# A change to a kernel

A Trainium2 kernel in raw Bass. Each change is traced through the code before it is run; then its result is given, and at the end why.

## The inputs

The reference program's inputs, by name, type and shape:

~~~text
L0_attn_x: float32 [2, 2048, 256]
L0_attn_qkv_w: float32 [768, 256]
L0_attn_qkv_b: float32 [768]
L0_attn_out_w: float32 [256, 256]
L0_attn_out_b: float32 [256]
L0_ffn_router_w0: float32 [256, 32]
L0_ffn_wg0: float32 [32, 256, 128]
L0_ffn_wu0: float32 [32, 256, 128]
L0_ffn_wd0: float32 [32, 128, 256]
L0_ffn_router_w1: float32 [256, 32]
L0_ffn_wg1: float32 [32, 256, 128]
L0_ffn_wu1: float32 [32, 256, 128]
L0_ffn_wd1: float32 [32, 128, 256]
L1_attn_Wq: float32 [256, 256]
L1_attn_Wk: float32 [256, 256]
L1_attn_Wv: float32 [256, 256]
L1_attn_Wb: float32 [256, 16]
L1_attn_Wg: float32 [256, 16]
L1_attn_Wo: float32 [256, 256]
L1_attn_bo: float32 [256]
L1_attn_ln1_g: float32 [256]
L1_attn_ln1_b: float32 [256]
L1_attn_ln2_g: float32 [256]
L1_attn_ln2_b: float32 [256]
L1_attn_w1: float32 [256, 1024]
L1_attn_b1: float32 [1024]
L1_attn_w2: float32 [1024, 256]
L1_attn_b2: float32 [256]
L1_ffn_norm_g: float32 [256]
L1_ffn_norm_b: float32 [256]
L1_ffn_slot_g: float32 [256]
L1_ffn_slot_b: float32 [256]
L1_ffn_scale: float32 [1]
L1_ffn_slot_embeds: float32 [16, 64, 256]
L1_ffn_Wg: float32 [16, 256, 512]
L1_ffn_bg: float32 [16, 512]
L1_ffn_Wu: float32 [16, 256, 512]
L1_ffn_bu: float32 [16, 512]
L1_ffn_Wd: float32 [16, 512, 256]
L1_ffn_bd: float32 [16, 256]
~~~

## The kernel

This version passes the check below. Parts that the changes do not touch are left out, as marked.

~~~python
from contextlib import ExitStack
import numpy as np
import concourse.bass as bass
from concourse import mybir
F32 = mybir.dt.float32
BF16 = mybir.dt.bfloat16
I32 = mybir.dt.int32
U32 = mybir.dt.uint32
ALU = mybir.AluOpType
ACT = mybir.ActivationFunctionType
X = mybir.AxisListType.X
P = 128
D = 256
KD = D // P
B = 2
S = 2048
T = B * S
NT = T // P
ST = S // P
H = 16
HD = D // H
EPS = 1e-5
class Steps:
    def __init__(self, sem, per=1, ahead=2):
        self.sem, self.per, self.ahead = sem, per, ahead
    def prime(self, eng):
        eng.sem_inc(self.sem, self.per * self.ahead)
    def at(self, t, j=None):
        return t * self.per + (self.ahead * self.per + (self.per if j is None else j))
    def before(self, t, back=None):
        back = self.ahead if back is None else back
        return t * self.per + (self.ahead - back + 1) * self.per
class Transfers:
    def __init__(self, sems, per=1, soft=False):
        self.sems, self.per, self.primed, self.ring = sems, per, 0 if soft else 32, len(sems)
    def prime(self, eng):
        for s in self.sems:
            eng.sem_inc(s, 32 * self.per)
    def at(self, t, p):
        step = 32 // self.ring
        return t * (step * self.per) + (self.primed + 32 - step * p) * self.per
# ... lines 42 to 45 left out
    def before(self, t, p):
        step = 32 // self.ring
        return t * (step * self.per) + (32 - step * p) * self.per
def hold(eng, gate):
    eng.sem_inc(gate, 1)
# ... lines 51 to 65 left out
class Semaphores:
# ... lines 67 to 72 left out
    def take(self, name, soft=False):
        if soft:
            return self.lasting.enter_context(self.nc.semaphore(name))
# ... lines 76 to 80 left out
            def _(sp):
                for sem in self.taken:
                    sp.sem_clear(sem)
        self.ctx.close()
        self.taken = []
class Phase:
    def __init__(self, nc, name, sems):
        self.nc, self.name, self.sems, self.ctx = nc, name, sems, ExitStack()
# ... lines 89 to 93 left out
    def sb(self, name, shape, dt=F32):
        return self.ctx.enter_context(self.nc.sbuf_tensor(f"{self.name}_{name}", shape, dt))
    def ps(self, name, shape, dt=F32):
        return self.ctx.enter_context(self.nc.psum_tensor(f"{self.name}_{name}", shape, dt))
    def sem(self, name, soft=False):
        return self.sems.take(f"{self.name}_{name}", soft)
    def steps(self, name, per=1, ahead=2):
        return Steps(self.sem(name), per, ahead)
    def transfers(self, name, per=1, soft=False, ring=2):
        return Transfers([self.sem(f"{name}{p}", soft) for p in range(ring)], per, soft)
# ... lines 104 to 111 left out
        def _(pool):
            pool.memset(ident[:, :], 0.0).then_inc(zeroed, 1)
            pool.wait_ge(zeroed, 1)
            pool.affine_select(out=ident[:, :], in_=ident[:, :], compare_op=ALU.not_equal, fill=1.0,
                               base=0, pattern=[[-1, P]], channel_multiplier=1).then_inc(made, 1)
            pool.wait_ge(made, 1)
GT = 4
GP = GT * P
# ... lines 120 to 141 left out
    both = np.stack([lay(cos), lay(sin)], axis=1)
# ... lines 143 to 166 left out
        gate = ph.sem("gate")
# ... lines 168 to 181 left out
        block = ph.block()
        @block.sync
        def _(sp):
            x_landed.prime(sp)
            sp.dma_start(w_in[:, :, :], qkv_w.rearrange("(c p) d -> p c d", p=P)).then_inc(w_in_landed, 16)
            sp.dma_start(bias[:, :], row_broadcast(qkv_b)).then_inc(consts_in, 16)
            sp.dma_start(rope_sb[:, :, :, :], rope).then_inc(consts_in, 16)
            def load(t, p):
                sp.wait_ge(norm.sem, norm.before(t))
                hold(sp, gate)
                sp.dma_start(x_in[:, p, :, :], x[bass.ds(t * GP, GP), :].rearrange("(n q) c -> q n c", q=P)).then_inc(x_landed.sems[p], 32)
            staged(sp, N, load)
# ... lines 194 to 289 left out
def phase_attention(nc, sems, qk_sb, v_sb, o_sb, ident, ident_bf, zeros, slots_x, slots_y, zeroed):
    PARTS = 3
    PAIRS = 6 * HD
# ... lines 293 to 306 stand in the diff
    UI = ITEMS // CH
    QI = UI // GS
    LEAD = 6
    with Phase(nc, "att", sems) as ph:
        k_stack = ph.sb("k_stack", [P, 2, ST, ROWS], BF16)
        q_stack = ph.sb("q_stack", [P, 2, ST, PAIRS], BF16)
# ... lines 313 to 319 stand in the diff
        sums = ph.sb("sums", [P, NT, H])
        maxes = ph.sb("maxes", [P, 2, ST, CH])
# ... lines 322 to 329 stand in the diff
        set_up = ph.sem("set_up")
# ... lines 331 to 333 left out
        gate = ph.sem("gate")
        turned = ph.steps("turned", KINDS)
        kept = ph.steps("kept", KINDS)
        max_scores = ph.steps("max_scores", ITEMS)
        reduced = ph.steps("reduced", ITEMS)
        max_found = ph.steps("max_found", CH)
# ... lines 340 to 347 stand in the diff
        o_summed = ph.steps("o_summed", CH)
        o_out = ph.steps("o_out", 2 * CH)
        divided = ph.sem("divided")
        block = ph.block()
        def heads(step):
# ... lines 353 to 357 left out
            def rounds(eng):
# ... lines 359 to 362 left out
                    head(h * 2 + 1, h, 1, 2)
# ... lines 364 to 369 stand in the diff
            return (n, p, c + 1) if c + 1 < CH else (n + 1, 1 - p, 0)
        def item(n, p, j, q):
            i = QI * (j + LEAD) + q
            return (n, p, i) if i < ITEMS else (n + 1, 1 - p, i - ITEMS)
        @block.sync
        def _(sp):
            zero_slots(nc, sp, zeros, slots_x, slots_y, zeroed)
            sp.wait_ge(zeroed, 16 * ZEROINGS)
# ... lines 378 to 470 left out
        def _(pe):
# ... lines 472 to 498 left out
            def first_pass(n, p, i):
                tile, c = divmod(i, CH)
                if i == 0:
# ... lines 502 to 530 stand in the diff
                c, g = divmod(j, GS)
                def seek(q):
# ... lines 533 to 542 stand in the diff
                    turn_output(*previous(n, c))
# ... lines 544 to 551 left out
                if g == 3 and (c + 1 < CH or left >= 1):
# ... lines 553 to 565 stand in the diff
                turn_keys(0, 0, g)
# ... lines 567 to 576 left out
        def _(act):
# ... lines 578 to 590 left out
            def keep_output(n, chunk):
                act.wait_ge(pv.sem, pv.at(n, (chunk + 1) * GS))
                act.wait_ge(o_turned.sem, o_turned.at(n, chunk))
                nc.scalar.copy(o_t[:, :], ps_o[:, :]).then_inc(o_kept.sem, 1)
# ... lines 595 to 605 stand in the diff
# ... lines 606 to 622 left out
        def _(v):
# ... lines 624 to 627 left out
            v.memset(k_stack[:, 1, :, PAIRS:ROWS], 1.0).then_inc(set_up, 1)
            v.memset(v_h[:, :, :, HD:VW], 0.0).then_inc(set_up, 1)
            v.wait_ge(set_up, 3)
            v.memset(v_h[:, :, :, HD:HD + 1], 1.0).then_inc(set_up, 1)
# ... lines 632 to 638 stand in the diff
                v.wait_ge(reduced.sem, reduced.at(n, (c + 1) * UI))
                v.wait_ge(max_split.sem, max_split.at(n, 4 * (c - 1)))
                v.tensor_reduce(neg_max[:, c % 2, :], maxes[:, p, c * WT:(c + 1) * WT, :], X, ALU.max,
                                negate=True).then_inc(max_found.sem, 1)
# ... lines 643 to 691 left out
        ps_x = [ph.ps(f"ps_x{k}", [P, GP]) for k in range(KD)]
        ps_y = ph.ps("ps_y", [P, GT, D])
        ps_l = [ph.ps(f"ps_l{i}", [P, GT, 2 * GE]) for i in range(2)]
        gate = ph.sem("gate")
# ... lines 696 to 713 left out
        block = ph.block()
# ... lines 715 to 842 left out
        both = ph.sb("both", [P, NT, GE], BF16)
        before = ph.sb("before", [P, NT + 1, GE], BF16)
# ... lines 845 to 865 left out
        block = ph.block()
# ... lines 867 to 957 left out
        def _(act):
            act.wait_ge(step, n["shifted"])
            nc.scalar.activation(work[:, :, :, :], work[:, :, :, :], ACT.Exp).then_inc(exped, 1)
            nc.scalar.activation(gap[:, :, :, :], gap[:, :, :, :], ACT.Exp).then_inc(exped, 1)
# ... lines 962 to 992 left out
    rows = slots_x.shape[0]
# ... lines 994 to 1019 left out
        gate = ph.sem("gate")
# ... lines 1021 to 1031 left out
        stored = ph.transfers("stored")
        block = ph.block()
# ... lines 1034 to 1058 left out
        def _(pool):
            if g == 0:
                for to in range(G):
                    scatter_tokens(pool, to, xn_sb, pos, slots_x, scattered[to])
                pool.wait_ge(scattered[G - 1], 16 * SCATTERS)
# ... lines 1064 to 1113 left out
        def _(v):
            for s in (h_ready, h_t_ready):
                s.prime(v)
            def multiply(t, p):
                v.wait_ge(silu.sem, silu.at(t))
                v.tensor_tensor(h[:, p % 2, :], gs[:, p % 2, :], ps_g[p % 2][:, HID:2 * HID], ALU.mult).then_inc(h_ready.sem, 1)
            def keep_h(t, p):
                v.wait_ge(h_turned.sem, h_turned.at(t))
                v.tensor_copy(h_t[:, p % 2, :], ps_h[p % 2][:, 0:P]).then_inc(h_t_ready.sem, 1)
            staged(v, N, multiply, keep_h, unroll=2 * GT)
PW = 3 * D + 2 * H
# ... lines 1125 to 1154 left out
        gate = ph.sem("gate")
# ... lines 1156 to 1176 left out
        stored = ph.transfers("stored")
        block = ph.block()
# ... lines 1179 to 1338 left out
CL = 16
NC = T // CL
NCB = S // CL
# ... lines 1342 to 1348 stand in the diff
        qk_in = ph.sb("qk_in", [P, 2, 2 * D])
        k_t = ph.sb("k_t", [P, 2, KD, P])
# ... lines 1351 to 1356 stand in the diff
        set_up = ph.sem("set_up")
        landed = ph.transfers("landed")
        turned = ph.steps("turned")
        kept = ph.steps("kept", 3)
        grams = ph.steps("grams", 2)
# ... lines 1362 to 1367 stand in the diff
        @block.sync
# ... lines 1369 to 1374 stand in the diff
                sp.dma_start(qk_in[:, p, :], proj[bass.ds(t * P, P), 0:2 * D]).then_inc(landed.sems[p], 32)
            def store(t, p):
                sp.wait_ge(selected.sem, selected.at(t))
# ... lines 1378 to 1385 stand in the diff
                s.prime(pe)
            def turn(t, p):
                pe.wait_ge(landed.sems[p], landed.at(t, p))
# ... lines 1389 to 1423 left out
        def _(v):
# ... lines 1425 to 1431 left out
            def select(t, p):
                v.wait_ge(stored.sems[p], stored.before(t, p))
                for pair in range(2):
                    got = ps_g[pair][:, :, 0:256].rearrange("q r (x i) -> q r x i", i=32)
# ... lines 1436 to 1438 left out
                    for i in range(2):
                        v.scalar_tensor_tensor(out[:, p, pair, i], got[:, i, :, CL:2 * CL], halves[:, 1:2], tmp[:, pair, i],
                                               ALU.mult, ALU.add).then_inc(selected.sem, 1)
# ... lines 1442 to 1472 stand in the diff
            return x[r // 2 * S:(r // 2 + 1) * S]
        @block.sync
# ... lines 1475 to 1498 stand in the diff
                    load(r + 1)
# ... lines 1500 to 1564 stand in the diff
                v.memset(t_t[:, :, t, :, t], 1.0).then_inc(t_clear, 1)
# ... lines 1566 to 1581 stand in the diff
    with Phase(nc, "mix", sems) as ph:
        pr = ph.sb("pr", [P, LOADS, PW])
        tp_in = ph.sb("tp_in", [P, LOADS, 2 * H, CL])
        fac_in = ph.sb("fac_in", [P, LOADS, 2, H])
        ends = ph.sb("ends", [P, B, H])
        ends_wide = ph.sb("ends_wide", [P, B, H, HD])
        b_gam = ph.sb("b_gam", [P, 2, H])
# ... lines 1589 to 1596 stand in the diff
        ps_e = ph.ps("ps_e", [P, GP])
        gate = ph.sem("gate")
# ... lines 1599 to 1602 left out
        landed = ph.transfers("landed", 3, ring=LOADS)
        wide_t = ph.steps("wide_t", 2, LOADS)
        wide_p = ph.steps("wide_p", 2, LOADS)
        kv_scaled = ph.steps("kv_scaled", 3, LOADS)
# ... lines 1607 to 1617 stand in the diff
# ... lines 1618 to 1621 left out
        def _(sp):
# ... lines 1623 to 1626 left out
            def load(t, p):
# ... lines 1628 to 1635 left out
                sp.dma_start(pr[:, p, :], proj[bass.ds(t * P, P), :]).then_inc(landed.sems[p], 32)
                sp.dma_start(tp_in[:, p].rearrange("q x t -> q (x t)"),
                             t_p[bass.ds(t * P, P)].rearrange("n a r x -> n (a r x)")).then_inc(landed.sems[p], 32)
# ... lines 1639 to 1654 stand in the diff
            qk_scaled.prime(pool)
            pool.wait_ge(ends_in, 16)
            pool.tensor_copy(ends_wide[:, :, :, :], ends[:, :, :].unsqueeze(3).to_broadcast([P, B, H, HD])).then_inc(ends_wid, 1)
            def wide_of(x):
                return x.unsqueeze(2).to_broadcast([P, H, HD])
            def third(p, i):
                return pr[:, p, i * D:(i + 1) * D].rearrange("q (h d) -> q h d", h=H)
            def scale_kv(t, p):
                beta = pr[:, p, 3 * D:3 * D + H]
# ... lines 1664 to 1670 left out
                pool.tensor_tensor(k_v[:, p % 2, :, 0, :], third(p, 1), wide_of(b_gam[:, p % 2, :]), ALU.mult).then_inc(kv_scaled.sem, 1)
            def scale_qk(t, p):
# ... lines 1673 to 1681 stand in the diff
            for s in (firsts, seconds, turned):
                s.prime(pe)
            pe.wait_ge(ends_wid, 1)
            for i in range(B):
                for half in range(KD):
                    c = (i * KD + half) * P
                    mm = pe.transpose(ps_e[:, c:c + P], ends_wide[:, i, half * HALF:(half + 1) * HALF, :].rearrange("q h d -> q (h d)"), ident[:, :])
            mm.then_inc(ends_turned, 1)
            def first(t, p):
                pe.wait_ge(wide_t.sem, wide_t.at(t))
                pe.wait_ge(kv_scaled.sem, kv_scaled.at(t))
                pe.wait_ge(x_kept.sem, x_kept.before(t))
                hold(pe, gate)
                for h in range(H):
                    for r in range(4):
                        own = slice(32 * r, 32 * r + 32)
                        mm = pe.matmul(ps_x[p % 2][own, 32 * h:32 * h + 32], wide[own, p % 2, place(h), :, :].rearrange("q a t -> q (a t)"),
                                       k_v[own, p % 2, h, :, :].rearrange("q a d -> q (a d)"), start=True, stop=True, skip_group_check=True)
                mm.then_inc(firsts.sem, 1)
            def second(t, p):
# ... lines 1702 to 1705 left out
                for h in range(H):
                    for r in range(4):
                        own = slice(32 * r, 32 * r + 32)
                        mm = pe.matmul(ps_y[p % 2][own, 32 * h:32 * h + 32], wide[own, p % 2, H + place(h), :, :].rearrange("q a t -> q (a t)"),
# ... lines 1710 to 1719 stand in the diff
            staged(pe, NT, first, second, turn)
        @block.scalar
        def _(act):
# ... lines 1723 to 1727 left out
            def widen_t(t, p):
                act.wait_ge(landed.sems[p], landed.at(t, p))
                act.wait_ge(firsts.sem, firsts.before(t))
                widen(p, slice(0, H), wide_t)
            def keep_x(t, p):
# ... lines 1733 to 1739 stand in the diff
# ... lines 1740 to 1750 left out
# ... lines 1751 to 1765 stand in the diff
    SETS = B * KD
    with Phase(nc, "chain", sems) as ph:
# ... lines 1768 to 1777 left out
        gate = ph.sem("gate")
        cleared = ph.sem("cleared")
# ... lines 1780 to 1787 left out
        stored = ph.transfers("stored", SETS)
        block = ph.block()
# ... lines 1790 to 1792 left out
        def _(sp):
# ... lines 1794 to 1796 left out
            def load(t, p):
# ... lines 1798 to 1800 left out
                for s in range(SETS):
                    b, half = divmod(s, KD)
                    sp.dma_start(k_in[32 * s:32 * s + CL, p, :, :],
                                 k_end.rearrange("(n t) x -> n t x", t=CL)[bass.ds(t * CB + b * NCB, CB)][:, :, half * P:(half + 1) * P].rearrange("n t x -> t n x")).then_inc(k_landed.sems[p], 32)
            def store(t, p):
# ... lines 1806 to 1808 left out
                for s in range(SETS):
                    b, half = divmod(s, KD)
# ... lines 1811 to 1917 left out
        rows = ph.sb("rows", [P, 4, D])
# ... lines 1919 to 1938 left out
        gate = ph.sem("gate")
# ... lines 1940 to 1964 left out
        block = ph.block()
# ... lines 1966 to 2136 left out
        rows = ph.sb("rows", [P, 2, D])
# ... lines 2138 to 2144 left out
        ps = [ph.ps(f"ps{i}", [P, KD, GP]) for i in range(2)]
        ps_b = ph.ps("ps_b", [P, P])
        gate = ph.sem("gate")
# ... lines 2148 to 2157 left out
        block = ph.block()
        HALVES = JT // GT
        @block.sync
        def _(sp):
            sp.dma_start(se[:, :, :, :].rearrange("q a n c -> q (a n) c"),
                         slot_embeds.rearrange("e s d -> (e s) d").rearrange("(n p) c -> p n c", p=P)).then_inc(consts_in, 16)
            sp.dma_start(rows[:, 0, :], row_broadcast(slot_g)).then_inc(consts_in, 16)
            sp.dma_start(rows[:, 1, :], row_broadcast(slot_b)).then_inc(consts_in, 16)
            sp.dma_start(scale_col[:, :], row_broadcast(scale)).then_inc(consts_in, 16)
            for i, vec in enumerate((bg, bu)):
                sp.dma_start(bias_rows[i * SE * FT:(i + 1) * SE * FT, :], vec.rearrange("e (f p) -> (e f) p", p=P)).then_inc(consts_in, 16)
        @block.scalar
        def _(act):
            fetched.prime(act)
            def fetch(t, p):
                act.wait_ge(turned.sem, turned.before(t))
                hold(act, gate)
                nc.scalar.copy(flat(xs[:, p]), flat(xf_sb[:, bass.ds(t * GT, GT), :])).then_inc(fetched.sem, 1)
            staged(act, N, fetch)
# ... lines 2177 to 2244 left out
        ps = [ph.ps(f"ps{i}", [P, GP]) for i in range(TB)]
        ps_r = [ph.ps(f"ps_r{i}", [P, GP]) for i in range(2)]
        gate = ph.sem("gate")
# ... lines 2248 to 2251 left out
        sums = ph.steps("sums")
# ... lines 2253 to 2256 left out
        stored = ph.transfers("stored", TB)
        block = ph.block()
# ... lines 2259 to 2264 left out
        def _(sp):
            stored.prime(sp)
            def store(t, p, b):
                for i in range(TB):
                    sp.wait_ge(kept.sem, kept.at(t, i + 1))
                    hold(sp, gate)
                    sp.dma_start(logits_t[b * TB + i, bass.ds(t - b * JT, 1), :, :].rearrange("a q c -> q (a c)"),
                                 logit[:, p, i, :]).then_inc(stored.sems[p], 32)
            per_sequence(sp, store)
# ... lines 2274 to 2357 left out
        ps_s = ph.ps("ps_s", [P, KD, NS])
        gate = ph.sem("gate")
# ... lines 2360 to 2365 left out
        sums = ph.steps("sums")
# ... lines 2367 to 2369 left out
        block = ph.block()
# ... lines 2371 to 2451 left out
RING = 4
def load_soft_expert(sp, t, p, buffers, weights, landed):
    for dst, src in zip(buffers, weights):
# ... lines 2455 to 2467 left out
        gate = ph.sem("gate")
# ... lines 2469 to 2475 left out
        block = ph.block()
# ... lines 2477 to 2489 left out
        def _(pool):
            fetched.prime(pool)
            def fetch(t, p):
                pool.wait_ge(hiddens.sem, hiddens.before(t))
                hold(pool, gate)
                pool.tensor_copy(cols[:, p, :, :], bias_cols[:, :, bass.ds(t, 1), :].rearrange("q i a f -> q i (a f)")).then_inc(fetched.sem, 1)
            staged(pool, SE, fetch)
# ... lines 2497 to 2565 left out
        gate = ph.sem("gate")
# ... lines 2567 to 2574 left out
        stored = ph.transfers("stored")
        block = ph.block()
# ... lines 2577 to 2594 left out
        def _(pool):
            widened.prime(pool)
            def widen(t, p):
                pool.wait_ge(spread.sem, spread.before(t))
                hold(pool, gate)
                pool.tensor_copy(wide[:, p, :, :], token_neg_max[:, bass.ds(t * GT, GT)].unsqueeze(2).to_broadcast([P, GT, P])).then_inc(widened.sem, 1)
            staged(pool, N, widen)
# ... lines 2602 to 2657 left out
def two_layers(nc, t, out):
    scratch = {}
    for name, shape in (("slots_x", [G * (SLOTS + P), D]), ("slots_y", [G * (SLOTS + P), D]), ("proj", [T, PW]),
                        ("gram", [T, 2 * H * CL]), ("t_p", [T, 2, 2, LW]), ("factors", [T, 2, H]),
                        ("u_o", [T, 2, D]), ("k_end", [T, D]), ("delta_out", [T, D]), ("logits_t", [NT // GT, JT, P, GP])):
        scratch[name] = nc.dram_tensor(name, shape, F32, kind="Internal").ap()
    slots_x, slots_y, proj, gram, t_p, factors, u_o, k_end, delta_out, logits_t = scratch.values()
# ... lines 2665 to 2668 left out
    with ExitStack() as sems, ExitStack() as whole:
        def held(ctx, name, shape, dt=F32):
            return ctx.enter_context(nc.sbuf_tensor(name, shape, dt))
# ... lines 2672 to 2674 left out
        ident = held(whole, "ident", [P, P])
        ident_bf = held(whole, "ident_bf", [P, P], BF16)
        layer = sems.enter_context(Semaphores(nc, sems))
# ... lines 2678 to 2687 left out
                def _(v):
                    v.tensor_copy(ident_bf[:, :], ident[:, :]).then_inc(set_up, 1)
                    v.memset(zeros[:, :], 0.0).then_inc(set_up, 1)
                    v.wait_ge(set_up, 2)
# ... lines 2692 to 2701 left out
                def _(sp):
                    load_gate_up(sp, w_gu, *experts[0][:2], w_landed[0])
# ... lines 2704 to 2714 left out
        phase_combine(nc, layer, x_sb, z_sb, weight, pos, slots_y, attn1("Wq", "Wk", "Wv"), attn1("Wb", "Wg"),
                      *attn1("ln1_g", "ln1_b"), proj, ident)
# ... lines 2717 to 2724 stand in the diff
            layer.clear()
            phase_chain(nc, layer, w_q, gam_col, halves, u_o, k_end, delta_out, ident)
# ... lines 2727 to 2736 left out
        with ExitStack() as ctx:
# ... lines 2738 to 2740 left out
            landed = Transfers([layer.take(f"soft_landed{p}") for p in range(RING)], 3, soft=True)
            with nc.Block() as block:
                @block.sync
                def _(sp):
                    for e in range(RING):
                        load_soft_expert(sp, e, e, buffers, weights, landed)
# ... lines 2747 to 2771 left out
~~~

## The check

Each version is built for the chip and then run in the instruction-level simulator with its race detector on. The run must end, and the outputs must be finite and agree with the reference within bounds. A version can fail by a data race, a semaphore race, a deadlock, NaN or inf, wrong values, a read of memory that it has not written, or a refusal by the build. The simulator fills memory that was never written with NaN and refuses most reads of bytes that still belong to an earlier tile. The race detector takes semaphore waits and drains, with what follows from them, as order. Queue order serves between TensorE's matmuls and transposes, except in the row-tile case below; on another engine it does not order a compute instruction's write after an earlier compute instruction's read, whatever the distance. It also counts as data races, when nothing orders them, two engines on one PSUM bank and 32-partition quadrant, reads included; two matmuls from different row tiles of one tiling mode into one bank and quadrant; and two Pool instructions in which different Q7 cores both read or both write the same 16 partitions, the cores being counted from each operand's start partition. A wait on an engine's compute instruction covers its earlier compute instructions. Most reads of SBUF or PSUM bytes last written under another tensor's name are refused, padding included.

## Change 1, to the kernel above

~~~diff
--- before.py
+++ after.py
@@ -293,14 +293,14 @@
     ROWS = PAIRS + PARTS
     W = 512
     CH = S // W
-    NH = 2
+    BANKS = 3
     GK = 4
     VW = 32
     STEPS = S // W * (ST // GK)
     GS = ST // GK
     WT = W // P
     TG = 1024 // P
-    RING = 4
+    RING = 2
     SCALE = float(HD) ** -0.5
     KINDS = 4
     ITEMS = ST * CH
@@ -313,7 +313,7 @@
         rest = ph.sb("rest", [P, 2, ST, HD])
         k_t = ph.sb("k_t", [P, 2, S], BF16)
         q_t = ph.sb("q_t", [P, 2, S], BF16)
-        prob = ph.sb("prob", [P, RING, 2, W])
+        prob = ph.sb("prob", [P, RING * GK, W])
         v_h = ph.sb("v_h", [P, 2, ST, VW])
         o_t = ph.sb("o_t", [P, W])
         o_sum = ph.sb("o_sum", [P, 2, WT, HD + 1])
@@ -322,8 +322,8 @@
         neg_max = ph.sb("neg_max", [P, 2, WT])
         max_rest = ph.sb("max_rest", [P, 2, WT])
         max_parts = ph.sb("max_parts", [P, 2, WT, 4], BF16)
-        ps_m = [ph.ps(f"ps_m{i}", [P, W]) for i in range(2)]
-        ps_s = [ph.ps(f"ps_s{i}", [P, 2 * W]) for i in range(NH)]
+        ps_m = [ph.ps(f"ps_m{i}", [P, W]) for i in range(BANKS)]
+        ps_s = [ph.ps(f"ps_s{i}", [P, W]) for i in range(BANKS)]
         ps_o = ph.ps("ps_o", [P, W])
         ps_tro = ph.ps("ps_tr", [P, W])
         ps_tr = ps_tro[:, :].bitcast(BF16)
@@ -340,8 +340,8 @@
         max_split = ph.steps("max_split", 4 * CH)
         max_turned = ph.steps("max_turned", CH)
         max_kept = ph.steps("max_kept", CH)
-        scores = ph.steps("scores", STEPS * NH)
-        expd = ph.steps("expd", STEPS * NH)
+        scores = ph.steps("scores", ITEMS)
+        expd = ph.steps("expd", ITEMS)
         pv = ph.steps("pv", STEPS)
         o_kept = ph.steps("o_kept", CH)
         o_turned = ph.steps("o_turned", CH)
@@ -364,6 +364,13 @@
                 head(2 * H - 2, H - 1, 0, 1)
                 head(2 * H - 1, H - 1, 1, 0)
             return rounds
+        def bank(p, i):
+            return (i + p) % BANKS
+        def freed(p, i):
+            before = i - BANKS
+            if before < 0:
+                before = max(k for k in range(ITEMS - BANKS, ITEMS) if bank(1 - p, k) == bank(p, i)) - ITEMS
+            return before + 1
         def previous(n, c):
             return (n, c - 1) if c else (n - 1, CH - 1)
         def following(n, p, c):
@@ -502,29 +509,28 @@
                     pe.wait_ge(kept.sem, kept.at(n, 3))
                 if i == ITEMS // 2:
                     pe.wait_ge(kept.sem, kept.at(n, 4))
-                pe.wait_ge(reduced.sem, reduced.at(n, i - 1))
-                pe.matmul(ps_m[i % 2][:, :], q_t[0:PAIRS, p, tile * P:(tile + 1) * P],
+                pe.wait_ge(reduced.sem, reduced.at(n, freed(p, i)))
+                pe.matmul(ps_m[bank(p, i)][:, :], q_t[0:PAIRS, p, tile * P:(tile + 1) * P],
                           k_t[0:PAIRS, p, c * W:(c + 1) * W], start=True, stop=True).then_inc(max_scores.sem, 1)
-            def score(n, p, j, half):
+            def score(n, p, j, q):
                 chunk, group = divmod(j, GS)
-                if group == 0 and half == 0:
+                i = j * GK + q
+                if group == 0 and q == 0:
                     pe.wait_ge(max_kept.sem, max_kept.at(n, chunk + 1))
-                pe.wait_ge(expd.sem, expd.at(n, j * NH + half - NH + 1))
-                for i in range(2):
-                    tile = group * GK + half * 2 + i
-                    mm = pe.matmul(ps_s[half][:, i * W:(i + 1) * W], k_t[0:ROWS, p, tile * P:(tile + 1) * P],
-                                   q_t[0:ROWS, p, chunk * W:(chunk + 1) * W], start=True, stop=True)
-                mm.then_inc(scores.sem, 1)
+                pe.wait_ge(expd.sem, expd.at(n, freed(p, i)))
+                tile = group * GK + q
+                pe.matmul(ps_s[bank(p, i)][:, :], k_t[0:ROWS, p, tile * P:(tile + 1) * P],
+                          q_t[0:ROWS, p, chunk * W:(chunk + 1) * W], start=True, stop=True).then_inc(scores.sem, 1)
             def against_v(n, p, j):
                 chunk, group = divmod(j, GS)
                 if j == 0:
                     pe.wait_ge(v_copied.sem, v_copied.at(n))
                 if group == 0:
                     pe.wait_ge(o_kept.sem, o_kept.at(n, chunk))
-                pe.wait_ge(expd.sem, expd.at(n, j * NH + NH))
+                pe.wait_ge(expd.sem, expd.at(n, (j + 1) * GK))
                 for i in range(GK):
                     mm = pe.matmul(ps_o[i * VW:(i + 1) * VW, :], v_h[:, p, group * GK + i, :],
-                                   prob[:, (j * NH + i // 2) % RING, i % 2, :],
+                                   prob[:, (j * GK + i) % (RING * GK), :],
                                    start=(group == 0), stop=(group == GS - 1), skip_group_check=True)
                 mm.then_inc(pv.sem, 1)
             def step(n, h, p, j, left, first):
@@ -533,10 +539,11 @@
                     m, pm, i = item(n, p, j, q)
                     if left >= (1 if j + LEAD >= STEPS else 0):
                         first_pass(m, pm, i)
-                for half in range(NH):
+                for q in range(GK):
                     if left >= 0:
-                        score(n, p, j, half)
-                    seek(half)
+                        score(n, p, j, q)
+                    if q < QI - 1:
+                        seek(q)
                 if g == 1 and not (first and c == 0):
                     if left >= 0:
                         pe.wait_ge(max_kept.sem, max_kept.at(n, c + 1))
@@ -553,13 +560,12 @@
                     if left >= 1 and (c + 1 < CH or left >= 2):
                         pe.wait_ge(kept.sem, kept.at(n + 1, c + 2))
                     turn_max(*following(n, p, c))
-                seek(2)
                 if j:
                     if left >= 0:
                         against_v(n, p, j - 1)
                 elif not first:
                     against_v(n - 1, 1 - p, STEPS - 1)
-                seek(3)
+                seek(QI - 1)
             turn_queries(0, 0, 0)
             for g in range(2):
                 pe.wait_ge(kept.sem, kept.at(0, g + 1))
@@ -595,11 +601,10 @@
             def step(n, h, p, j, left, first):
                 c, g = divmod(j, GS)
                 if left >= 0:
-                    for half in range(NH):
-                        i = j * NH + half
+                    for i in range(j * GK, (j + 1) * GK):
                         act.wait_ge(scores.sem, scores.at(n, i + 1))
-                        act.wait_ge(pv.sem, pv.at(n, j - RING // NH + 1))
-                        nc.scalar.activation(prob[:, i % RING, :, :].rearrange("q a w -> q (a w)"), ps_s[half][:, :],
+                        act.wait_ge(pv.sem, pv.at(n, j - RING + 1))
+                        nc.scalar.activation(prob[:, i % (RING * GK), :], ps_s[bank(p, i)][:, :],
                                              ACT.Exp, scale=SCALE).then_inc(expd.sem, 1)
                 if g == 0 and not (first and c == 0):
                     keep_output(*previous(n, c))
@@ -632,7 +637,7 @@
             def reduce(n, p, i):
                 tile, c = divmod(i, CH)
                 v.wait_ge(max_scores.sem, max_scores.at(n, i + 1))
-                v.tensor_reduce(maxes[:, p, tile, c:c + 1], ps_m[i % 2][:, :], X, ALU.max).then_inc(reduced.sem, 1)
+                v.tensor_reduce(maxes[:, p, tile, c:c + 1], ps_m[bank(p, i)][:, :], X, ALU.max).then_inc(reduced.sem, 1)
                 if i % UI == UI - 1:
                     find_max(n, p, i // UI)
             def find_max(n, p, c):
@@ -1342,7 +1347,7 @@
 HR = H // 2
 LW = HR * CL
 CPT = P // CL
-def phase_gram(nc, sems, proj, gram, halves, ident):
+def phase_gram(nc, sems, proj, gram, factors, decay, gains, halves, ident):
     HC = P // 32
     with Phase(nc, "gram", sems) as ph:
         by_block = ph.sb("by_block", [P, CPT])
@@ -1351,6 +1356,11 @@
         rhs = ph.sb("rhs", [P, 2, 2 * KD, HC, 2, 32])
         tmp = ph.sb("tmp", [P, 2, 2, 8, CL])
         out = ph.sb("out", [P, 2, 2, 2, 8, CL])
+        bg = ph.sb("bg", [P, B, CL, 2 * H])
+        beta = ph.sb("beta", [P, 2, HR, CL])
+        g = ph.sb("g", [P, 2, HR, CL])
+        gam = ph.sb("gam", [P, HR, CL])
+        fac = ph.sb("fac", [P, B, CL, 2, H])
         ps_t = [ph.ps(f"ps_t{i}", [P, 2 * KD, P]) for i in range(2)]
         ps_g = [ph.ps(f"ps_g{i}", [P, 2, GP]) for i in range(2)]
         gate = ph.sem("gate")
@@ -1362,6 +1372,13 @@
         halved = ph.steps("halved", 2)
         selected = ph.steps("selected", 4)
         stored = ph.transfers("stored")
+        bg_in = ph.sem("bg_in")
+        cleared = ph.sem("cleared")
+        gates = ph.steps("gates", 4)
+        decays = ph.steps("decays", 2 * (CL - 1))
+        decayed = ph.steps("decayed", 2)
+        facs = ph.steps("facs", 4)
+        fac_out = ph.sem("fac_out")
         block = ph.block()
         def idle(t, p):
             pass
@@ -1369,6 +1386,8 @@
         def _(sp):
             for s in (landed, stored):
                 s.prime(sp)
+            for b in range(B):
+                sp.dma_start(bg[:, b, :, :], proj[b * S:(b + 1) * S, 3 * D:PW].rearrange("(n t) c -> n t c", t=CL)).then_inc(bg_in, 16)
             def load(t, p):
                 sp.wait_ge(turned.sem, turned.before(t))
                 hold(sp, gate)
@@ -1378,8 +1397,57 @@
                 hold(sp, gate)
                 sp.dma_start(gram[bass.ds(t * P, P), :], out[:, p].rearrange("q a b x i -> q (a b x i)")).then_inc(stored.sems[p], 32)
             staged(sp, NT, load, idle, store)
+            for b in range(B):
+                sp.wait_ge(facs.sem, facs.at(2 * b + 1))
+                sp.dma_start(factors[b * S:(b + 1) * S].rearrange("(n t) a h -> n (t a h)", t=CL),
+                             fac[:, b].rearrange("q t a h -> q (t a h)")).then_inc(fac_out, 16)
             for t in (NT - 2, NT - 1):
                 sp.wait_ge(stored.sems[t % 2], stored.at(t, t % 2))
+            sp.wait_ge(fac_out, 16 * B)
+        @block.gpsimd
+        def _(pool):
+            for s in (gates, decays, decayed, facs):
+                s.prime(pool)
+            pool.memset(decay[:, :, :, :, :], 0.0).then_inc(cleared, 1)
+            pool.memset(gains[:, :, :, :, :], 0.0).then_inc(cleared, 1)
+            pool.wait_ge(cleared, 2)
+            for t in range(CL):
+                pool.memset(decay[:, :, t, :, t], 1.0).then_inc(cleared, 1)
+                pool.memset(gains[:, :, t, :, t], 1.0).then_inc(cleared, 1)
+            pool.wait_ge(bg_in, 16 * B)
+            pool.wait_ge(cleared, 2 + 2 * CL)
+            for r in range(2 * B):
+                b, p = divmod(r, 2)
+                pool.wait_ge(decayed.sem, decayed.before(r))
+                for i in range(2):
+                    own = slice(4 * i, 4 * i + 4)
+                    pool.tensor_copy(g[:, p, own, :].rearrange("q (f e) t -> q f e t", f=2),
+                                     by_head(bg[:, b, :, H:2 * H], p, i)).then_inc(gates.sem, 1)
+                    pool.tensor_copy(beta[:, p, own, :].rearrange("q (f e) t -> q f e t", f=2),
+                                     by_head(bg[:, b, :, 0:H], p, i)).then_inc(gates.sem, 1)
+                pool.wait_ge(gates.sem, gates.at(r))
+                for t in range(1, CL):
+                    if t > 1:
+                        pool.wait_ge(decays.sem, decays.at(r, 2 * (t - 1)))
+                    pool.tensor_tensor(decay[:, r, 0:t, :, t], decay[:, r, 0:t, :, t - 1],
+                                       g[:, p, :, t].unsqueeze(1).to_broadcast([P, t, HR]), ALU.mult).then_inc(decays.sem, 1)
+                    pool.tensor_tensor(gains[:, r, t, :, 0:t], gains[:, r, t - 1, :, 0:t],
+                                       g[:, p, :, t].unsqueeze(2).to_broadcast([P, HR, t]), ALU.mult).then_inc(decays.sem, 1)
+                pool.wait_ge(decays.sem, decays.at(r))
+                pool.wait_ge(facs.sem, facs.before(r, 1))
+                pool.tensor_tensor(gam[:, :, :], decay[:, r, 0, :, :], g[:, p, :, 0:1].to_broadcast([P, HR, CL]),
+                                   ALU.mult).then_inc(decayed.sem, 1)
+                pool.tensor_tensor(gains[:, r, :, :, :], gains[:, r, :, :, :],
+                                   beta[:, p, :, :].rearrange("q h t -> q t h").unsqueeze(3).to_broadcast([P, CL, HR, CL]),
+                                   ALU.mult).then_inc(decayed.sem, 1)
+                pool.wait_ge(decayed.sem, decayed.at(r))
+                for i in range(2):
+                    own = slice(4 * i, 4 * i + 4)
+                    pool.tensor_copy(by_head(fac[:, b, :, 0, :], p, i),
+                                     gam[:, own, :].rearrange("q (f e) t -> q f e t", f=2)).then_inc(facs.sem, 1)
+                    pool.tensor_copy(by_head(fac[:, b, :, 1, :], p, i),
+                                     decay[:, r, :, own, CL - 1].rearrange("q t (f e) -> q f e t", f=2)).then_inc(facs.sem, 1)
+            pool.wait_ge(facs.sem, facs.at(2 * B - 1))
         @block.tensor
         def _(pe):
             for s in (turned, grams):
@@ -1442,31 +1510,16 @@
             staged(v, NT, select)
 def by_head(x, pair, i):
     return x.rearrange("q t (f r s e) -> q t f r s e", f=2, r=2, s=2)[:, :, :, pair, i, :].rearrange("q t f e -> q f e t")
-def phase_lanes(nc, sems, proj, gram, t_p, factors):
+def phase_lanes(nc, sems, gram, decay, gains, t_p):
     ROUNDS = 2 * B
     with Phase(nc, "lanes", sems) as ph:
-        bg = ph.sb("bg", [P, B, CL, 2 * H])
         g_in = ph.sb("g_in", [P, 2, CL, 2, 2, LW // 2])
-        neg_b = ph.sb("neg_b", [P, 2, HR, CL])
-        g = ph.sb("g", [P, 2, HR, CL])
-        decay = ph.sb("decay", [P, 2, CL, HR, CL])
-        gam = ph.sb("gam", [P, 2, HR, CL])
-        a_neg = ph.sb("a_neg", [P, 2, CL, HR, CL])
         prod = ph.sb("prod", [P, (CL - 1) * HR * (CL - 1)])
         t_t = ph.sb("t_t", [P, 2, CL, HR, CL])
-        p_t = ph.sb("p_t", [P, 2, CL, HR, CL])
-        fac = ph.sb("fac", [P, B, CL, 2, H])
-        bg_in = ph.sem("bg_in")
-        decay_clear = ph.sem("decay_clear")
         t_clear = ph.sem("t_clear")
         landed = ph.transfers("landed")
-        gates = ph.steps("gates", 4)
-        decays = ph.steps("decays", CL)
-        a_negs = ph.steps("a_negs", 2)
-        p_ts = ph.steps("p_ts")
+        sums = ph.steps("sums", 2)
         t_ts = ph.steps("t_ts", 2 * (CL - 1))
-        facs = ph.steps("facs", 4)
-        fac_out = ph.sem("fac_out")
         stored = ph.transfers("stored", 2)
         block = ph.block()
         def rows(x, r):
@@ -1475,24 +1528,18 @@
         def _(sp):
             for s in (landed, stored):
                 s.prime(sp)
-            for b in range(B):
-                sp.dma_start(bg[:, b, :, :], proj[b * S:(b + 1) * S, 3 * D:PW].rearrange("(n t) c -> n t c", t=CL)).then_inc(bg_in, 16)
             def load(r):
                 p = r % 2
-                sp.wait_ge(p_ts.sem, p_ts.before(r))
+                sp.wait_ge(sums.sem, sums.before(r))
                 sp.dma_start(g_in[:, p].rearrange("q t r a x -> q t (r a x)"),
                              rows(gram, r).rearrange("(n t) c -> n t c", t=CL)[:, :, p * 2 * LW:(p + 1) * 2 * LW]).then_inc(landed.sems[p], 32)
             def store(r):
                 p = r % 2
                 dst = rows(t_p, r).rearrange("(n t) a r x -> n t a r x", t=CL)
-                sp.wait_ge(p_ts.sem, p_ts.at(r))
-                sp.dma_start(dst[:, :, 1, p, :], p_t[:, p].rearrange("q j h t -> q j (h t)")).then_inc(stored.sems[p], 32)
+                sp.wait_ge(sums.sem, sums.at(r))
+                sp.dma_start(dst[:, :, 1, p, :], decay[:, r].rearrange("q j h t -> q j (h t)")).then_inc(stored.sems[p], 32)
                 sp.wait_ge(t_ts.sem, t_ts.at(r))
                 sp.dma_start(dst[:, :, 0, p, :], t_t[:, p].rearrange("q j h t -> q j (h t)")).then_inc(stored.sems[p], 32)
-                if p:
-                    sp.wait_ge(facs.sem, facs.at(r))
-                    sp.dma_start(rows(factors, r).rearrange("(n t) a h -> n (t a h)", t=CL),
-                                 fac[:, r // 2].rearrange("q t a h -> q (t a h)")).then_inc(fac_out, 16)
             load(0)
             for r in range(ROUNDS):
                 if r + 1 < ROUNDS:
@@ -1500,65 +1547,10 @@
                 store(r)
             for r in (ROUNDS - 2, ROUNDS - 1):
                 sp.wait_ge(stored.sems[r % 2], stored.at(r, r % 2))
-            sp.wait_ge(fac_out, 16 * B)
-        @block.scalar
-        def _(act):
-            for s in (gates, facs):
-                s.prime(act)
-            act.wait_ge(bg_in, 16 * B)
-            for r in range(ROUNDS):
-                b, p = divmod(r, 2)
-                act.wait_ge(decays.sem, decays.before(r))
-                act.wait_ge(a_negs.sem, a_negs.before(r))
-                for i in range(2):
-                    own = slice(4 * i, 4 * i + 4)
-                    nc.scalar.copy(g[:, p, own, :].rearrange("q (f e) t -> q f e t", f=2),
-                                   by_head(bg[:, b, :, H:2 * H], p, i)).then_inc(gates.sem, 1)
-                    nc.scalar.mul(neg_b[:, p, own, :].rearrange("q (f e) t -> q f e t", f=2),
-                                  by_head(bg[:, b, :, 0:H], p, i), -1.0).then_inc(gates.sem, 1)
-                act.wait_ge(decays.sem, decays.at(r))
-                for i in range(2):
-                    own = slice(4 * i, 4 * i + 4)
-                    nc.scalar.copy(by_head(fac[:, b, :, 0, :], p, i),
-                                   gam[:, p, own, :].rearrange("q (f e) t -> q f e t", f=2)).then_inc(facs.sem, 1)
-                    nc.scalar.copy(by_head(fac[:, b, :, 1, :], p, i),
-                                   decay[:, p, :, own, CL - 1].rearrange("q t (f e) -> q f e t", f=2)).then_inc(facs.sem, 1)
-        @block.gpsimd
-        def _(pool):
-            for s in (decays, a_negs, p_ts):
-                s.prime(pool)
-            pool.memset(decay[:, :, :, :, :], 0.0).then_inc(decay_clear, 1)
-            pool.wait_ge(decay_clear, 1)
-            for t in range(CL):
-                pool.memset(decay[:, :, t, :, t], 1.0).then_inc(decay_clear, 1)
-            pool.wait_ge(decay_clear, 1 + CL)
-            for r in range(ROUNDS):
-                p = r % 2
-                pool.wait_ge(gates.sem, gates.at(r))
-                pool.wait_ge(facs.sem, facs.before(r))
-                for t in range(1, CL):
-                    if t > 1:
-                        pool.wait_ge(decays.sem, decays.at(r, t - 1))
-                    pool.tensor_tensor(decay[:, p, 0:t, :, t], decay[:, p, 0:t, :, t - 1],
-                                       g[:, p, :, t].unsqueeze(1).to_broadcast([P, t, HR]), ALU.mult).then_inc(decays.sem, 1)
-                pool.wait_ge(decays.sem, decays.at(r, CL - 1))
-                pool.tensor_tensor(gam[:, p, :, :], decay[:, p, 0, :, :], g[:, p, :, 0:1].to_broadcast([P, HR, CL]),
-                                   ALU.mult).then_inc(decays.sem, 1)
-                two = decay[:, p].rearrange("q j (r h) t -> q j r (h t)", r=2)
-                pool.wait_ge(landed.sems[p], landed.at(r, p))
-                pool.wait_ge(t_ts.sem, t_ts.before(r))
-                pool.tensor_tensor(a_neg[:, p].rearrange("q j (r h) t -> q j r (h t)", r=2), g_in[:, p, :, :, 0, :], two,
-                                   ALU.mult).then_inc(a_negs.sem, 1)
-                pool.wait_ge(a_negs.sem, a_negs.at(r, 1))
-                flat_a = a_neg[:, p].rearrange("q j h t -> q j (h t)")
-                pool.tensor_tensor(flat_a, flat_a, neg_b[:, p].rearrange("q h t -> q (h t)").unsqueeze(1).to_broadcast([P, CL, LW]),
-                                   ALU.mult).then_inc(a_negs.sem, 1)
-                pool.wait_ge(stored.sems[p], stored.before(r, p))
-                pool.tensor_tensor(p_t[:, p].rearrange("q j (r h) t -> q j r (h t)", r=2), g_in[:, p, :, :, 1, :], two,
-                                   ALU.mult).then_inc(p_ts.sem, 1)
         @block.vector
         def _(v):
             t_ts.prime(v)
+            sums.prime(v)
             v.memset(t_t[:, :, :, :, :], 0.0).then_inc(t_clear, 1)
             v.wait_ge(t_clear, 1)
             for t in range(CL):
@@ -1566,16 +1558,19 @@
             v.wait_ge(t_clear, 1 + CL)
             for r in range(ROUNDS):
                 p = r % 2
-                v.wait_ge(a_negs.sem, a_negs.at(r))
+                v.wait_ge(landed.sems[p], landed.at(r, p))
                 v.wait_ge(stored.sems[p], stored.before(r, p))
+                for a, scale in ((0, gains), (1, decay)):
+                    two = scale[:, r].rearrange("q j (r h) t -> q j r (h t)", r=2)
+                    v.tensor_tensor(two, g_in[:, p, :, :, a, :], two, ALU.mult).then_inc(sums.sem, 1)
+                v.wait_ge(sums.sem, sums.at(r))
                 for t in range(1, CL):
                     v.wait_ge(t_ts.sem, t_ts.at(r, 2 * (t - 1)))
                     terms = prod[:, 0:t * HR * t].rearrange("q (i h j) -> q i h j", i=t, h=HR)
-                    v.tensor_tensor(terms, t_t[:, p, 0:t, :, 0:t],
-                                    a_neg[:, p, 0:t, :, t].rearrange("q j h -> q h j").unsqueeze(1).to_broadcast([P, t, HR, t]),
+                    v.tensor_tensor(terms, t_t[:, p, 0:t, :, 0:t], gains[:, r, t, :, 0:t].unsqueeze(1).to_broadcast([P, t, HR, t]),
                                     ALU.mult).then_inc(t_ts.sem, 1)
                     v.wait_ge(t_ts.sem, t_ts.at(r, 2 * t - 1))
-                    v.tensor_reduce(t_t[:, p, 0:t, :, t], terms, X, ALU.add).then_inc(t_ts.sem, 1)
+                    v.tensor_reduce(t_t[:, p, 0:t, :, t], terms, X, ALU.add, negate=True).then_inc(t_ts.sem, 1)
 def phase_mix(nc, sems, proj, t_p, factors, halves, w_q, gam_col, u_o, k_end, ident):
     LOADS = 4
     HALF = H // 2
@@ -1589,8 +1584,9 @@
         wide = ph.sb("wide", [P, 2, 2 * H, 2, CL])
         k_v = ph.sb("k_v", [P, 2, H, 2, HD])
         q_gam = ph.sb("q_gam", [P, 2, H, HD])
-        k_out = ph.sb("k_out", [P, 2, H, HD])
-        nat = ph.sb("nat", [P, 2, 4, H, HD])
+        k_out = ph.sb("k_out", [P, LOADS, H, HD])
+        nat = ph.sb("nat", [P, 2, 3, H, HD])
+        u_y = ph.sb("u_y", [P, LOADS, 2, H, HD])
         ps_x = [ph.ps(f"ps_x{i}", [P, GP]) for i in range(2)]
         ps_y = [ph.ps(f"ps_y{i}", [P, GP]) for i in range(2)]
         ps_t = [ph.ps(f"ps_t{i}", [P, GP]) for i in range(2)]
@@ -1607,11 +1603,12 @@
         qk_scaled = ph.steps("qk_scaled", 2, LOADS)
         firsts = ph.steps("firsts")
         x_kept = ph.steps("x_kept", 2)
+        u_kept = ph.steps("u_kept")
         seconds = ph.steps("seconds")
         y_kept = ph.steps("y_kept", 2)
         turned = ph.steps("turned")
         w_q_kept = ph.steps("w_q_kept", KD)
-        stored = ph.transfers("stored", 2)
+        stored = ph.transfers("stored", 2, ring=LOADS)
         block = ph.block()
         def idle(t, p):
             pass
@@ -1639,16 +1636,18 @@
                 sp.dma_start(fac_in[:, p].rearrange("q a h -> q (a h)"),
                              factors[bass.ds(t * P, P)].rearrange("n a h -> n (a h)")).then_inc(landed.sems[p], 32)
             def store(t, p):
+                sp.wait_ge(u_kept.sem, u_kept.at(t))
+                hold(sp, gate)
                 sp.wait_ge(y_kept.sem, y_kept.at(t))
                 hold(sp, gate)
                 sp.dma_start(u_o[bass.ds(t * P, P)].rearrange("n a x -> n (a x)"),
-                             nat[:, p % 2, 1:3].rearrange("q a h d -> q (a h d)")).then_inc(stored.sems[p % 2], 32)
+                             u_y[:, p].rearrange("q a h d -> q (a h d)")).then_inc(stored.sems[p], 32)
                 sp.wait_ge(qk_scaled.sem, qk_scaled.at(t))
                 hold(sp, gate)
-                sp.dma_start(k_end[bass.ds(t * P, P), :], k_out[:, p % 2].rearrange("q h d -> q (h d)")).then_inc(stored.sems[p % 2], 32)
+                sp.dma_start(k_end[bass.ds(t * P, P), :], k_out[:, p].rearrange("q h d -> q (h d)")).then_inc(stored.sems[p], 32)
             staged(sp, NT, load, idle, idle, idle, idle, store, unroll=LOADS)
-            for t in (NT - 2, NT - 1):
-                sp.wait_ge(stored.sems[t % 2], stored.at(t, t % 2))
+            for t in range(NT - LOADS, NT):
+                sp.wait_ge(stored.sems[t % LOADS], stored.at(t, t % LOADS))
         @block.gpsimd
         def _(pool):
             kv_scaled.prime(pool)
@@ -1673,9 +1672,9 @@
                 pool.wait_ge(y_kept.sem, y_kept.before(t))
                 hold(pool, gate)
                 pool.tensor_tensor(q_gam[:, p % 2, :, :], third(p, 0), wide_of(fac_in[:, p, 0, :]), ALU.mult).then_inc(qk_scaled.sem, 1)
-                pool.wait_ge(stored.sems[p % 2], stored.before(t, p % 2))
-                hold(pool, gate)
-                pool.tensor_tensor(k_out[:, p % 2, :, :], third(p, 1), wide_of(fac_in[:, p, 1, :]), ALU.mult).then_inc(qk_scaled.sem, 1)
+                pool.wait_ge(stored.sems[p], stored.before(t, p))
+                hold(pool, gate)
+                pool.tensor_tensor(k_out[:, p, :, :], third(p, 1), wide_of(fac_in[:, p, 1, :]), ALU.mult).then_inc(qk_scaled.sem, 1)
             staged(pool, NT, scale_kv, scale_qk, unroll=LOADS)
         @block.tensor
         def _(pe):
@@ -1710,10 +1709,10 @@
                                        nat[own, p, 0:2, h, :], start=True, stop=True, skip_group_check=True)
                 mm.then_inc(seconds.sem, 1)
             def turn(t, p):
-                pe.wait_ge(y_kept.sem, y_kept.at(t))
+                pe.wait_ge(y_kept.sem, y_kept.at(t, 1))
                 pe.wait_ge(w_q_kept.sem, w_q_kept.before(t))
                 for half in range(KD):
-                    for i, a in enumerate((0, 3)):
+                    for i, a in enumerate((0, 2)):
                         c = (half * 2 + i) * P
                         mm = pe.transpose(ps_t[p % 2][:, c:c + P], nat[:, p, a, half * HALF:(half + 1) * HALF, :].rearrange("q h d -> q (h d)"), ident[:, :])
                 mm.then_inc(turned.sem, 1)
@@ -1733,7 +1732,7 @@
                 act.wait_ge(seconds.sem, seconds.before(t))
                 widen(p, slice(H, 2 * H), wide_p)
                 act.wait_ge(firsts.sem, firsts.at(t))
-                act.wait_ge(stored.sems[p % 2], stored.before(t, p % 2))
+                act.wait_ge(u_kept.sem, u_kept.before(t))
                 act.wait_ge(turned.sem, turned.before(t))
                 for a in range(2):
                     nc.scalar.copy(nat[:, p % 2, a, :, :], ps_x[p % 2].rearrange("q (h a d) -> q h a d", a=2, d=HD)[:, :, a, :]).then_inc(x_kept.sem, 1)
@@ -1751,15 +1750,19 @@
         @block.vector
         def _(v):
             y_kept.prime(v)
+            u_kept.prime(v)
+            def keep_u(t, p):
+                v.wait_ge(x_kept.sem, x_kept.at(t))
+                v.wait_ge(stored.sems[p], stored.before(t, p))
+                v.tensor_copy(u_y[:, p, 0, :, :], nat[:, p % 2, 1, :, :]).then_inc(u_kept.sem, 1)
             def keep_y(t, p):
                 got = ps_y[p % 2].rearrange("q (h a d) -> q h a d", a=2, d=HD)
                 v.wait_ge(seconds.sem, seconds.at(t))
                 v.wait_ge(qk_scaled.sem, qk_scaled.at(t, 1))
-                v.wait_ge(stored.sems[p], stored.before(t, p))
                 v.wait_ge(turned.sem, turned.before(t))
-                v.tensor_tensor(nat[:, p, 3, :, :], got[:, :, 0, :], q_gam[:, p % 2, :, :], ALU.subtract).then_inc(y_kept.sem, 1)
-                v.tensor_copy(nat[:, p, 2, :, :], got[:, :, 1, :]).then_inc(y_kept.sem, 1)
-            staged(v, NT, keep_y)
+                v.tensor_tensor(nat[:, p % 2, 2, :, :], got[:, :, 0, :], q_gam[:, p % 2, :, :], ALU.subtract).then_inc(y_kept.sem, 1)
+                v.tensor_copy(u_y[:, p, 1, :, :], got[:, :, 1, :]).then_inc(y_kept.sem, 1)
+            staged(v, NT, keep_u, keep_y, unroll=LOADS)
 CB = 4
 def phase_chain(nc, sems, w_q, gam_col, halves, u_o, k_end, o_dram, ident):
     N = NCB // CB
@@ -2717,8 +2720,11 @@
         layer.clear()
         with ExitStack() as ctx:
             halves = held(ctx, "halves", [P, 2])
-            phase_gram(nc, layer, proj, gram, halves, ident)
-            phase_lanes(nc, layer, proj, gram, t_p, factors)
+            with ExitStack() as lanes:
+                decay = held(lanes, "decay", [P, 2 * B, CL, HR, CL])
+                gains = held(lanes, "gains", [P, 2 * B, CL, HR, CL])
+                phase_gram(nc, layer, proj, gram, factors, decay, gains, halves, ident)
+                phase_lanes(nc, layer, gram, decay, gains, t_p)
             w_q = held(ctx, "w_q", [P, KD, NC, 2, CL])
             gam_col = held(ctx, "gam_col", [P, KD, NC])
             phase_mix(nc, layer, proj, t_p, factors, halves, w_q, gam_col, u_o, k_end, ident)
~~~

### Trace

**Step 1. The hunks in order.**
- Attention constants: `BANKS = 3` replaces `NH`, and `RING` goes from 4 to 2.
- `prob` becomes `[P, 8, W]`. `ps_m` and `ps_s` are three one-bank tiles each. `scores` and `expd` count 64 per head. `bank` and `freed` are new.
- PE `first_pass`, `score`, `against_v` and the place of `seek` change, as do ACT's exponentials and DVE's `reduce`.
- `phase_gram` gains Pool work that makes `decay`, `gains` and `fac`, plus the DMAs for `bg` and `factors`.
- `phase_lanes` loses its ACT and Pool blocks. DVE scales in place and reduces with `negate=True`.
- `phase_mix`: `u_y` is new, `nat` has 3 parts, `k_out` and `stored` have four slots, and `keep_u` and `u_kept` are new.
- The caller allocates `decay` and `gains` around gram and lanes.

**Step 2. PSUM in attention.** 3 + 3 + `ps_o` + `ps_tr` = 8 one-bank tiles of 2 KiB. The Trainium skill gives eight banks per partition (PSUM page), so this fits exactly. Each matmul writes 512 fp32, one bank.

**Step 3. Does `freed` name the last user across a head change?** ITEMS = 64.
- Inside a head, item 5 waits count 3, that is items 0 to 2, and item 2 shares its bank.
- For p = 0 after p = 1, items 61, 62, 63 sat in banks 2, 0, 1. Item 0 (bank 0) gets 62 − 64 + 1 = −1; item 1 gets 0; item 2 gets −2.
- For p = 1 after p = 0 the banks were 1, 2, 0. Item 0 (bank 1) gets −2, item 1 gets −1, item 2 gets 0.
- `at(n, −1)` is 64n + 127, which is reached once item 62 of the previous head is reduced. For n = 0 the prime is 128, so the wait passes.

Writer and reader agree: PE, ACT and DVE all use `bank(p, i)`, and both `reduced` and `expd` gate the rewrite. No bank is shared unordered.

**Step 4. `prob` slots.** Step j writes slots 4(j % 2) to +3, and 64 % 8 = 0 keeps this true over heads. ACT waits `pv.at(n, j - RING + 1)` = j − 1 steps done, so step j − 2, the last reader, is finished. `against_v` waits `expd.at(n, (j + 1) * GK)` before reading the four. Closed both ways.

**Step 5. Can PE and ACT block each other?** In step j, score q = 3 needs the exponential of q = 0 in the same step. That needs scores q = 0, already issued, and pv of j − 2, issued in PE step j − 1.
- ACT must first finish the tail of step j − 1. `keep_output` there waits the pv that PE issues in step j − 1 itself, after its scores, so it precedes PE step j.
- `seek(2)` now comes before `turn_output` and `turn_max`. Its item 4k + 2 needs reduces only through 4k − 1, the previous group, so a DVE that stops between reduces for one of those turns is not starved.
- The rest of ACT's tail and DVE's step order are left out. No printed line makes the tail need a later PE step.

**Step 6. Gram, Pool set-up.** `bg` is `[128, 2, 16, 32]`, loaded from 128 × 16 rows of `proj[:, 3*D:PW]`, two DMAs of 16 against `bg_in` 32. The zero memsets are waited (2) before the diagonals, and the diagonals (2 + 32) before use. Every byte of `decay` and `gains` is written before a read.

**Step 7. Gram, the recurrence.**
- `gates` primes 8, and r = 0 waits 12.
- `decays` has 30 per round: t = 2 waits two more than the round's base, t = 15 waits 28, then `at(r)` waits 30.
- Column t of `decay` reads column t − 1; row t of `gains` reads row t − 1, columns 0 to t − 1, whose last is the diagonal 1.

Each read-after-write has its wait, as consecutive Pool instructions demand. `g` and `beta` at r = 2 wait `decayed.before(2)` = 6 = 4 + 2, so round 0's readers are done. `gam` is single: `facs.before(r, 1)` = 4r + 8, so all of round r − 1 was copied. The in-place multiply by `beta` follows `decays.at(r)`; its operands have three free dimensions, as does the replaced Pool code's `two`. All operands start at partition 0, so no two Q7 cores share partitions.

**Step 8. `factors`.** Sync waits `facs.at(1)` = 16 = 8 + 4 + 4 for b = 0 and `at(3)` = 24 for b = 1, then `fac_out` 32. `fac` is filled by both rounds of each b. Whether gram already had a Pool block lies in left-out lines.

**Step 9. Lanes arithmetic: is the layout right?** Old `a_neg[j, h, t]` was gram × decay × (−beta at t). New `gains[t, h, j]` holds the decay from j to t times beta at t, multiplied by `g_in[t, (h j)]`, not `g_in[j, (h t)]`. That is equal only if part 0 of the gram is symmetric. A triangular system solved with beta and `k` implies key against key, and `select` takes complete 16-column blocks, so both triangles exist; the matmul that forms it is left out. The dropped sign returns in `negate=True` on the add reduction, the option already used for `neg_max`. The solve does not read the gains diagonal: `0:t` stops before it.

**Step 10. Lanes order.** `sums` primes 4. `load(2)` waits 6, so round 0's two multiplies have read `g_in`. `store(r)` waits 2r + 6 before reading `decay[:, r]`, which nobody writes again. Factors were copied in the previous phase, with Pool's final wait on `facs`. `t_t` keeps its `stored.before`, and `prod` its `t_ts` waits. The last `stored` waits precede freeing `decay`.

**Step 11. Mix buffers.** With ring 4 and per 2, `before(4, 0)` = 64 + 64 = 128 = prime 64 + two DMAs of 32, so slot 0 of `u_y` and `k_out` waits for both of t = 0's stores. `keep_y` writes `u_y[:, p, 1]` without that wait, but `keep_u(t)` waited earlier in the same stream. `nat[:, p%2, 0:2]` is rewritten by ACT after `u_kept.before` (t − 2), `seconds.before` and `turned.before`, all its readers. Part 2 waits `turned.before`. `turn` needs only `y_kept.at(t, 1)`, the subtract, and reads parts 0 and 2. The store takes u then y, in the old order.

**Step 12. Mix deadlock?** `keep_u(t)` needs store t − 4, which sync issues at step t + 1, after `load(t + 1)`. If that load waits four back, as the ahead of `wide_p` and `qk_scaled` suggests, it needs round t − 3. This requires `u_kept` and `y_kept` of t − 5, already past on DVE, and stores t − 7 or older. The chain descends. The load's own waits are left out.

**Step 13. Space.** Lanes goes from about 114 to 119 KiB and mix grows by 8 KiB. The held total cannot be formed. `decay` and `gains` leave before `w_q` comes.

**Step 14. Weighing.** No fault was found in the printed lines. The riskiest new access is `gains` used transposed against `g_in`, closed by key symmetry and `negate=True`; next is the three-bank wrap, closed by `freed`. The version should pass, with left-out ACT and load waits as the residual doubt.

Verdict before the run: it passes the check (chance of passing: 82 in 100).

### Result

The version passed the check. It also gave the right result on a Trainium2 chip.

## Why change 1 passed

A near version failed with a data race:

~~~text
PsumBankConflict: PSUM bank conflict (core 0): Activation READ(mix_ps_x0) and the earlier DVE READ(mix_ps_x0) both use PSUM bank 0, partitions 0-31, and nothing orders them: the earlier instruction is DVE instruction #3999 and engine Activation is only synchronized with DVE instructions through #3998.
Prior Instruction I-14159 : DVE TensorCopy wait:S[mix_stored0]>=64 out=[dt.float32@mix_u_y_set:[[2048, 128], [1, 256]]] in=[dt.float32@mix_ps_x0_set+16:[[512, 128], [32, 16], [1, 16]]]  update:S[mix_u_kept]++1
[cut]
~~~

From that version to this one:

~~~diff
--- before.py
+++ after.py
@@ -1691,5 +1691,4 @@
                 pe.wait_ge(kv_scaled.sem, kv_scaled.at(t))
                 pe.wait_ge(x_kept.sem, x_kept.before(t))
-                pe.wait_ge(u_kept.sem, u_kept.before(t))
                 hold(pe, gate)
                 for h in range(H):
@@ -1734,4 +1733,5 @@
                 widen(p, slice(H, 2 * H), wide_p)
                 act.wait_ge(firsts.sem, firsts.at(t))
+                act.wait_ge(u_kept.sem, u_kept.before(t))
                 act.wait_ge(turned.sem, turned.before(t))
                 for a in range(2):
@@ -1753,7 +1753,7 @@
             u_kept.prime(v)
             def keep_u(t, p):
-                v.wait_ge(firsts.sem, firsts.at(t))
+                v.wait_ge(x_kept.sem, x_kept.at(t))
                 v.wait_ge(stored.sems[p], stored.before(t, p))
-                v.tensor_copy(u_y[:, p, 0, :, :], ps_x[p % 2].rearrange("q (h a d) -> q h a d", a=2, d=HD)[:, :, 1, :]).then_inc(u_kept.sem, 1)
+                v.tensor_copy(u_y[:, p, 0, :, :], nat[:, p % 2, 1, :, :]).then_inc(u_kept.sem, 1)
             def keep_y(t, p):
                 got = ps_y[p % 2].rearrange("q (h a d) -> q h a d", a=2, d=HD)
~~~

The easiest place to break was the new DVE copy of u in the mix phase. Now `keep_u` starts with `v.wait_ge(x_kept.sem, x_kept.at(t))` and reads `nat[:, p % 2, 1, :, :]` in SBUF. `x_kept.at(t)` is 2t + 6: the prime of 4 plus both ACT copies of rounds 0 to t. Among the printed lines, only ACT's copies then read `ps_x`.

The near version let `keep_u` wait `firsts.at(t)` and read `ps_x[p % 2]` itself, so ACT and DVE both started after the same matmuls. The message names `Activation READ(mix_ps_x0)` and the earlier `DVE READ(mix_ps_x0)` on bank 0, partitions 0-31, with ACT synchronized only through #3998 and the copy being #3999. Its wait `mix_stored0]>=64` is the value of round 0. The PE wait on `u_kept` ordered only the rewrite of the bank, not the two readers.

The rule is the check's, and the Trainium skill's PSUM page says the same of hardware: reads against reads collide.

The move makes `nat` part 1 a buffer with a DVE reader, so `act.wait_ge(u_kept.sem, u_kept.before(t))` now stands before ACT rewrites it: t + 1, the prime of 2 plus rounds 0 to t − 2.

The trace in hindsight. Step 11 came nearest to the deciding place: it named the `u_kept`, `seconds` and `turned` waits before `nat` is rewritten and the ring-of-four wait for `u_y`. It did not ask which engines read `ps_x`, the risk that the near version's run shows, and step 14 ranked the transposed `gains` first. Steps 5, 8, 9 and 12 rested partly on left-out lines. The pass settles, for this run, the left-out waits of attention and of the mix load, the missing space total, and the use of the gram in the other index order; the chip's right result supports that last point too.

To carry over. When a copy moves to another engine, list every engine that reads the same PSUM bank and quadrant, since two reads on different engines need an order too. If the copy then reads an SBUF buffer instead, check that this buffer's next writer waits for the new reader.
